# A change to a kernel

A Trainium2 kernel in raw Bass. Each change is traced through the code before it is run; then its result is given, and at the end why.

## The inputs

From the reference program:

~~~python
kernel_name = 'mk_xattn_ffn_d1_seqx_r8_e438d3'
~~~

The reference program's inputs, by name, type and shape:

~~~text
x: float32 [64, 64, 128]
ctx_1024: float32 [64, 64, 128]
mask_BxS2_ff1: float32 [64, 64]
L0_xattn_Wq: float32 [128, 128]
L0_xattn_bq: float32 [128]
L0_xattn_Wk: float32 [128, 128]
L0_xattn_bk: float32 [128]
L0_xattn_Wv: float32 [128, 128]
L0_xattn_bv: float32 [128]
L0_xattn_Wo: float32 [128, 128]
L0_xattn_bo: float32 [128]
L0_ffn_gate_w: float32 [128, 8]
L0_ffn_c_fc: float32 [8, 128, 512]
L0_ffn_fc_bias: float32 [8, 1, 512]
L0_ffn_c_proj: float32 [8, 512, 128]
L0_ffn_proj_bias: float32 [8, 1, 128]
~~~

## The kernel

This version passes the check below. Parts that the changes do not touch are left out, as marked.

~~~python
from contextlib import ExitStack
import concourse.bass as bass
import numpy as np
from concourse import mybir
F32 = mybir.dt.float32
F32R = mybir.dt.float32r
BF16 = mybir.dt.bfloat16
I32 = mybir.dt.int32
U32 = mybir.dt.uint32
ALU = mybir.AluOpType
ACT = mybir.ActivationFunctionType
AX = mybir.AxisListType
P = 128
TG = 4
NOWHERE = 1.0e6
EPS = 1e-5
def wait_before(engine, sem, value, met):
    if not isinstance(value, int):
        value = engine.compute_val(value)
    engine.wait_ge(met, 1)
    engine.wait_ge(sem, value)
def wait_later(engine, sem, value):
    if not isinstance(value, int) or value > 0:
        engine.wait_ge(sem, value)
class Chain:
    def __init__(self, engine, sem, per, turn):
        self.engine, self.sem, self.per, self.base, self.k = engine, sem, per, turn * per, 0
    def step(self, instruction):
        self.k += 1
        instruction.then_inc(self.sem, 1)
        self.engine.wait_ge(self.sem, self.base + self.k)
    def mark(self, instruction):
        self.k += 1
        instruction.then_inc(self.sem, 1)
    def end(self):
        assert self.k == self.per, (self.k, self.per)
def xattn_moe(nc, x, ctx_in, mask, wq, bq, wk, bk, wv, bv, wo, bo, gate_w, c_fc, fc_bias, c_proj, proj_bias, out):
    B, S, D = x.shape
    E, _, HID = c_fc.shape
    N = B * S
    H, DH = 16, D // 16
    PAIRS = H // 2
    GROUPS = N // (TG * P)
    TILES = N // P
    BG = TG * P // S
    TOK = TG * P
    CAP = int(1.25 * N * 2 / E)
    J = CAP // P
    HC = HID // P
    LINE = 2 * N
    ROW = D + 3
    SCALE = float(np.float32(1.0) / np.sqrt(np.float32(DH)))
    LOOPS = (GROUPS - 2) // 2
    assert S == 64 and D == P and CAP == J * P and GROUPS % 2 == 0 and E == 8
    x_v = x.rearrange("b s d -> (b s) d").rearrange("(t p) d -> p t d", p=P)
    ctx_v = ctx_in.rearrange("b s d -> (b s) d").rearrange("(t p) d -> p t d", p=P)
    out_v = out.rearrange("b s d -> (b s) d").rearrange("(t p) d -> p t d", p=P)
    lines = nc.dram_tensor("lines", [E * LINE, ROW], F32, kind="Internal").ap()
    lines_fill = lines.rearrange("(e l) r -> e l r", e=E)[:, N:N + CAP, :].rearrange("e (p j) r -> p e (j r)", p=P)
    out_rows = out.rearrange("b s d -> (b s) d")
    with ExitStack() as stack:
        def sb(name, shape, dt=F32):
            return stack.enter_context(nc.sbuf_tensor(name, shape, dt))
        def sem(name):
            return stack.enter_context(nc.semaphore(name))
        bank = [stack.enter_context(nc.psum_tensor(f"bank{i}", [P, 512], F32)) for i in range(8)]
        score_bank, pt_bank, r_bank, o_bank, misc_a, misc_b = bank[0:2], bank[2], bank[3], bank[4:6], bank[6], bank[7]
        ident = sb("ident", [P, P])
        mask_rows = sb("mask_rows", [P, B, S], BF16)
        three_ones = sb("three_ones", [P, P], BF16)
        before = sb("before", [P, P], BF16)
        all_ones = sb("all_ones", [P, P], BF16)
        iota8 = sb("iota8", [P, E])
        sign = sb("sign", [P, 2, E])
        number = sb("number", [P, TILES])
        slot = sb("slot", [P, J])
# ... lines 77 to 118 left out
        row = [sb(f"row{i}", [P, TG, ROW]) for i in range(2)]
        rows_at = [sb(f"rows_at{i}", [P, TG, 2], I32) for i in range(2)]
        stats2 = sb("stats2", [P, TG, 6])
        aggr2 = sb("aggr2", [P, TG, 2])
        rstd2 = sb("rstd2", [P, 4, TG])
        x2T = sb("x2T", [P, TOK])
        logits = sb("logits", [P, TG, E])
        best = sb("best", [P, TG, 8])
        best_at = sb("best_at", [P, TG, 8], U32)
        chosen = sb("chosen", [P, TG, 2, E], BF16)
        signed = sb("signed", [P, TG, 2, E], BF16)
        gap = sb("gap", [P, 3, TG])
        place = sb("place", [P, TG, 2, E])
        place_f = sb("place_f", [P, TG, 2])
        start_i = sb("start_i", [P, E], I32)
        n_first = sb("n_first", [P, E])
        n_all = sb("n_all", [P, E])
        first_f = sb("first_f", [P, E])
        xs = [sb(f"xs{i}", [P, J, ROW]) for i in range(2)]
        fc_s = [sb(f"fc_s{i}", [P, HID]) for i in range(2)]
        pj_s = [sb(f"pj_s{i}", [P, HC, D]) for i in range(2)]
        xsT = [[sb(f"xsT{i}_{part}", [P, CAP], F32R) for part in ("high", "low")] for i in range(2)]
        fc_r = [[sb(f"fc_r{i}_{part}", [P, HID], F32R) for part in ("high", "low")] for i in range(2)]
        hT = sb("hT", [P, HC, CAP])
        y_s = [k_blk[0][:, 0:3, :].rearrange("p a b -> p (a b)")[:, 0:CAP].rearrange("p (j d) -> p j d", d=D),
               k_blk[0][:, 4:7, :].rearrange("p a b -> p (a b)")[:, 0:CAP].rearrange("p (j d) -> p j d", d=D)]
        y_at = [sb(f"y_at{i}", [P, J], I32) for i in range(2)]
        slot_w = [sb(f"slot_w{i}", [P, J]) for i in range(2)]
        slot_t = sb("slot_t", [P, 4, J])
        fill = xs[0]
        names = """bo_loaded gate_loaded w_loaded wk_loaded small_loaded x_loaded0 x_loaded ctx_loaded0 ctx_loaded1 k_placed0 k_placed1 mask_placed stats_done ones_made
            consts_made fill_made filled setup v_bias_done out_bias_done heads_made inverted ln1_step rstd1_half rstd1_done rstd2_half centred
            xn_done xT_done cT_done k_done q_done v_done attn_done x2T_done logits_done ranks_done bias_done ffn_loaded keys_cleared0 keys_cleared1 values_cleared
            xT_copied cT_copied k_copied q_copied v_copied x2T_copied biased
            scores_done top_done shifted exp_done sum_step recip_done probsT_done probsT_copied
            heads_done recipT_copied o_scaled o_joined res_done ln2_step rstd2_done row_done
            route_step chosen_done gap_exp place_step scattered0 scattered1
            window_step start_done xs_loaded0 xs_loaded1 fc_loaded0 fc_loaded1 pj_loaded0 pj_loaded1
            xsT_done xsT_step xsT_split fc_step fc_split up_done gelu_done down_done slot_step y_done y_step y_scattered0 y_scattered1
            stored""".split()
        s = {n: sem(n) for n in names}
        x_loaded0, ln1_step = s["x_loaded0"], s["ln1_step"]
        ctx_loaded, k_placed = [s["ctx_loaded0"], s["ctx_loaded1"]], [s["k_placed0"], s["k_placed1"]]
        scattered, xs_loaded = [s["scattered0"], s["scattered1"]], [s["xs_loaded0"], s["xs_loaded1"]]
        fc_loaded, pj_loaded = [s["fc_loaded0"], s["fc_loaded1"]], [s["pj_loaded0"], s["pj_loaded1"]]
        piece_loaded = [sem(f"piece_loaded{i}") for i in range(2)]
        y_scattered = [s["y_scattered0"], s["y_scattered1"]]
        AHEAD = 2
        LN1_STEPS, LN2_STEPS, ROUTE_STEPS, PLACE_STEPS, WINDOW_STEPS, SLOT_STEPS = 7, 8, 11, 7, 6, 6
        MIDDLE = dict(logits=0, choose=1, exp_gap=2, cT=0, xT=1, k=1, q=2, join1=2, attn=3, v=4, ranks=2, place=3, residual=5,
                      join0=6, normalise2=6, x2T=7)
        LAST = dict(logits=0, choose=1, exp_gap=2, ranks=1, place=2, join1=1, attn=2, residual=4, normalise2=6, x2T=7,
                    join0=6)
        def groups(engine, body):
            body(0, 0, 0, True, False)
            body(1, 0, 1, False, False)
            with engine.Fori(1, GROUPS // 2 - 1) as i:
                body(2 * i, i, 0, False, False)
                body(2 * i + 1, i, 1, False, False)
            body(GROUPS - 2, GROUPS // 2 - 1, 0, False, False)
            body(GROUPS - 1, GROUPS // 2 - 1, 1, False, True)
        def experts(engine, body):
            body(0, 0, 0, False)
            body(1, 0, 1, False)
            with engine.Fori(1, E // 2 - 1) as i:
                body(2 * i, i, 0, False)
                body(2 * i + 1, i, 1, False)
            body(E - 2, E // 2 - 1, 0, False)
            body(E - 1, E // 2 - 1, 1, True)
        block = stack.enter_context(nc.Block())
        @block.sync
        def _(sp):
            def load_ctx(g, par):
                sp.dma_start(ctx_s[par][:, :, :], ctx_v[:, bass.ds(g * TG, TG), :]).then_inc(ctx_loaded[par], 16)
            def store_residual(g):
                wait_before(sp, s["res_done"], g + 1, s["consts_made"])
                sp.dma_start(out_v[:, bass.ds(g * TG, TG), :], res[:, bass.ds(g * TG, TG), :]).then_inc(s["stored"], 16)
            def place_keys(g, par):
                wait_before(sp, s["k_copied"], g + 1, s["consts_made"])
                for pair in range(PAIRS):
                    r = slice(2 * DH * pair, 2 * DH * (pair + 1))
                    sp.dma_start(k_blk[par][r, pair, :], kT[r, :]).then_inc(k_placed[par], 16)
# ... lines 201 to 215 left out
            def body(g, half, par, first, last):
                if not (last or first):
                    wait_before(sp, s["cT_done"], g, s["consts_made"])
                    load_ctx(g + 1, 1 - par)
                if not last:
                    if not first:
                        wait_before(sp, s["scores_done"], BG * g, s["consts_made"])
                    place_keys(g + 1, 1 - par)
                if not first:
                    store_residual(g - 1)
            groups(sp, body)
            store_residual(GROUPS - 1)
            def load_weights(e, par):
                sp.dma_start(fc_s[par][:, :], c_fc.rearrange("e d h -> d e h")[:, bass.ds(e, 1), :].rearrange("d e h -> d (e h)")
                             ).then_inc(fc_loaded[par], 16)
                sp.dma_start(pj_s[par][:, :, :], c_proj.rearrange("e (c p) d -> p e c d", p=P)[:, bass.ds(e, 1), :, :]
                             .rearrange("p e c d -> p (e c) d")).then_inc(pj_loaded[par], 16)
            def window_start(e):
                return sp.value_load(start_i[0:1, bass.ds(e, 1)], min_val=0, max_val=E * LINE - CAP)
            def load_window(par, start):
                sp.dma_start(xs[par][:, :, :].rearrange("p j r -> p (j r)"),
                             lines[bass.ds(start, CAP), :].rearrange("(p j) r -> p (j r)", p=P)).then_inc(xs_loaded[par], 16)
            load_weights(0, 0)
            load_weights(1, 1)
            sp.wait_ge(s["start_done"], 1)
            starts = [window_start(e) for e in range(2)]
            for par in range(2):
                sp.wait_ge(scattered[par], 16 * 2 * TG * GROUPS // 2)
            for i, (j0, j1) in enumerate(((0, 4), (4, 8), (8, J))):
                sp.dma_start(xs[0][:, j0:j1, :], lines[bass.ds(starts[0], CAP), :].rearrange("(p j) r -> p j r", p=P)[:, j0:j1, :]
                             ).then_inc(s["xs_loaded0"] if i == 2 else piece_loaded[i], 16)
            load_window(1, starts[1])
            with sp.Fori(0, E // 2 - 1) as i:
                for par in range(2):
                    e = 2 * i + par
                    wait_before(sp, s["down_done"], J * (e + 1), s["consts_made"])
                    load_weights(e + 2, par)
                    wait_before(sp, s["slot_step"], SLOT_STEPS * (e + 1), s["consts_made"])
                    wait_before(sp, s["xsT_done"], 3 * (e + 1), s["consts_made"])
                    load_window(par, window_start(e + 2))
            sp.wait_ge(s["stored"], 16 * GROUPS)
        @block.gpsimd
        def _(pool):
            pool.memset(ident[:, :], 0.0).then_inc(s["consts_made"], 1)
            pool.memset(before[:, :], 1.0).then_inc(s["consts_made"], 1)
            pool.wait_ge(s["consts_made"], 2)
            pool.affine_select(out=ident[:, :], in_=ident[:, :], compare_op=ALU.not_equal, fill=1.0, base=0,
                               pattern=[[-1, P]], channel_multiplier=1).then_inc(s["consts_made"], 1)
            pool.affine_select(out=before[:, :], in_=before[:, :], compare_op=ALU.is_gt, fill=0.0, base=0,
                               pattern=[[1, P]], channel_multiplier=-1).then_inc(s["consts_made"], 1)
            pool.memset(eps_t[:, :], EPS)
            pool.memset(minus_t[:, :], -1.0)
            pool.memset(half_t[:, :], -0.5).then_inc(s["consts_made"], 1)
            pool.wait_ge(s["consts_made"], 5)
            def rstd(variance, half, out_, n, gate, done):
                pool.tensor_tensor(half, variance, eps_t[:, 0:n], ALU.add).then_inc(s["rstd1_half"], 1)
                pool.wait_ge(s["rstd1_half"], gate)
                pool.tensor_tensor(out_, half, half_t[:, 0:n], ALU.pow).then_inc(done, 1)
            def normalise1(g, par, loop=True):
                wait_later(pool, s["xT_done"], g - 1)
                x_g = res[:, bass.ds(g * TG, TG), :]
                m, q = (a[:, bass.ds(g * TG, TG)].rearrange("p (t b) -> p t b", b=1).to_broadcast([P, TG, D]) for a in (mean1, rstd1))
                pool.tensor_tensor(xn[par][:, :, :], x_g, m, ALU.subtract).then_inc(s["centred"], 1)
                pool.wait_ge(s["centred"], g)
                pool.tensor_tensor(xn[par][:, :, :], xn[par][:, :, :], q, ALU.mult).then_inc(s["xn_done"], 1)
            def bias_residual(g, read=False):
                if not read:
                    wait_before(pool, s["centred"], g, s["consts_made"])
                r = res[:, bass.ds(g * TG, TG), :]
                pool.tensor_tensor(r, r, out_bias[:, :].rearrange("p (a d) -> p a d", a=1).to_broadcast([P, TG, D]), ALU.add).then_inc(s["biased"], 1)
            pool.memset(k_blk[0][:, :, :], 0.0).then_inc(s["keys_cleared0"], 1)
            pool.wait_ge(ln1_step, LN1_STEPS)
            rstd(ln[:, 1, 0:TG], ln[:, 2, 0:TG], ln[:, 3, 0:TG], TG, 1, s["rstd1_done"])
            for i in range(2):
                pool.memset(v_blk[i][:, :, :, :, :], 0.0).then_inc(s["values_cleared"], 1)
            pool.iota(iota8[:, :], pattern=[[1, E]], base=0, channel_multiplier=0, allow_small_or_imprecise_dtypes=True)
            pool.iota(next_row[:, :, :], pattern=[[1, 2], [LINE, E]], base=N - 1, channel_multiplier=0, allow_small_or_imprecise_dtypes=True)
            pool.iota(middle[:, :], pattern=[[LINE, E]], base=N, channel_multiplier=0, allow_small_or_imprecise_dtypes=True)
            pool.iota(number[:, :], pattern=[[P, TILES]], base=0, channel_multiplier=1, allow_small_or_imprecise_dtypes=True)
            pool.iota(slot[:, :], pattern=[[1, J]], base=0, channel_multiplier=J, allow_small_or_imprecise_dtypes=True)
            pool.memset(all_ones[:, :], 1.0)
            pool.memset(sign[:, 0, :], -1.0)
            pool.memset(sign[:, 1, :], 1.0).then_inc(s["consts_made"], 1)
            pool.wait_ge(s["setup"], 4)
            for i in range(3):
                pool.dma_start(mask_rows[i:i + 1, :, :], mask_p[:, i, :]).then_inc(s["mask_placed"], 16)
            pool.memset(k_blk[1][:, :, :], 0.0).then_inc(s["keys_cleared1"], 1)
            pool.memset(fill[:, :, :], 0.0).then_inc(s["fill_made"], 1)
            pool.wait_ge(s["fill_made"], 1)
            pool.memset(fill[:, :, D + 2:D + 3], NOWHERE).then_inc(s["fill_made"], 1)
            pool.wait_ge(ln1_step, 2 * LN1_STEPS)
            rstd(ln[:, 1, TG:TILES], ln[:, 2, TG:TILES], ln[:, 3, TG:TILES], TILES - TG, 2, s["rstd1_done"])
            pool.wait_ge(s["rstd1_done"], 2)
            normalise1(1, 1)
            def route(g, half, par, tiles=range(TG)):
                wait_before(pool, s["place_step"], PLACE_STEPS * (g + 1), s["consts_made"])
                for t in tiles:
                    for k in range(2):
                        pool.indirect_dma_start(
                            lines, bass.IndirectOffsetOnAxis(ap=rows_at[par][:, t, k:k + 1], axis=0), row[par][:, t, :], None,
                            bounds_check=E * LINE - 1, oob_is_err=False).then_inc(scattered[par], 16)
            def power2(g):
                pool.wait_ge(s["ln2_step"], LN2_STEPS * (g + 1))
                wait_later(pool, s["row_done"], g)
                pool.tensor_tensor(rstd2[:, 2, :], aggr2[:, :, 0], minus_t[:, :], ALU.mult)
                rstd(aggr2[:, :, 1], rstd2[:, 0, :], rstd2[:, 1, :], TG, g + 3, s["rstd2_half"])
                pool.wait_ge(s["rstd2_half"], g + 1)
                pool.tensor_tensor(rstd2[:, 3, :], rstd2[:, 1, :], rstd2[:, 2, :], ALU.mult).then_inc(s["rstd2_done"], 1)
            def spread(n, k):
                wait_later(pool, s["heads_done"], n - 1)
                pool.wait_ge(s["inverted"], n + 1)
                pool.tensor_tensor(recip_rows[k % 2][:, :, :, :].rearrange("p a h c -> p a (h c)"),
                                   recip[:, k % 4, :].rearrange("p (a b) -> p a b", b=1).to_broadcast([P, PAIRS, 2 * DH]),
                                   half_rows[:, :, :].rearrange("p (b h) c -> p b (h c)", b=1).to_broadcast([P, PAIRS, 2 * DH]),
                                   ALU.mult).then_inc(s["recip_done"], 1)
            def body(g, half, par, first, last):
                at = LAST if last else MIDDLE
# ... lines 333 to 372 left out
        def _(act):
            for i, b_ in enumerate((bq, bk, bv)):
                act.dma_start(cols[:, i:i + 1], b_.rearrange("(p a) -> p a", a=1)).then_inc(s["small_loaded"], 16)
            act.dma_start(mask_in[:, :], mask).then_inc(s["small_loaded"], 16)
            def copy(dst, src, done, **bias):
                act.activation(dst, src, ACT.Identity, **bias).then_inc(done, 1)
            def copy_cT(g):
                act.wait_ge(s["cT_done"], g + 1)
                wait_later(act, s["v_done"], g)
                copy(cT[:, :], misc_a[:, :], s["cT_copied"])
            def copy_xT(g):
                act.wait_ge(s["xT_done"], g + 1)
                wait_later(act, s["q_done"], g)
                copy(xT[:, :], misc_b[:, :], s["xT_copied"])
            def copy_k(g, half, par):
                act.wait_ge(s["k_done"], g + 1)
                wait_later(act, k_placed[1 - par], 16 * PAIRS * (half if par == 0 else half + 1))
                copy(kT[:, :], misc_a[:, :], s["k_copied"], bias=cols[:, 1:2])
            def copy_q(g, par):
                act.wait_ge(s["q_done"], g + 1)
                for h2 in range(2):
                    copy(q_blk[par][:, :, h2, :], misc_a[:, :].rearrange("p (b q) -> p b q", b=BG), s["q_copied"],
                         bias=q_bias[:, h2:h2 + 1], scale=q_scale[:, h2:h2 + 1])
            def copy_v(g, par):
                act.wait_ge(s["v_done"], g + 1)
                for pp in range(2):
                    r = slice(S * pp, S * (pp + 1))
                    copy(v_blk[par][r, :, :, pp, :].rearrange("k b j c -> k (b j) c"),
                         misc_a[r, :].rearrange("k (a c) -> k a c", c=2 * DH), s["v_copied"])
            def exp(n, k):
                act.wait_ge(s["shifted"], n + 1)
                act.activation(probs[k % 4][:, :, :], probs[k % 4][:, :, :], ACT.Exp).then_inc(s["exp_done"], 1)
            def copy_probsT(n, b, first):
                act.wait_ge(s["probsT_done"], n + 1)
                if not (first and b < 2):
                    act.wait_ge(s["heads_done"], n - 1)
                copy(pT[b % 2][:, :], pt_bank[:, :], s["probsT_copied"])
            def copy_recipT(quad, first):
                act.wait_ge(s["heads_done"], 4 * (quad + 1))
                if not first:
                    act.wait_ge(s["o_scaled"], quad)
                copy(rT[:, :], r_bank[:, :], s["recipT_copied"])
            def copy_x2T(g):
                act.wait_ge(s["x2T_done"], g + 1)
                wait_later(act, s["logits_done"], g)
                copy(x2T[:, :], misc_a[:, :], s["x2T_copied"])
            def normalise2(g, half, par):
                act.wait_ge(s["rstd2_done"], g + 1)
                wait_later(act, scattered[par], 16 * 2 * TG * half)
                for t in range(TG):
                    last = act.activation(row[par][:, t, 0:D], res[:, bass.ds(g * TG + t, 1), :].rearrange("p a d -> p (a d)"),
                                          ACT.Identity, bias=rstd2[:, 3, t:t + 1], scale=rstd2[:, 1, t:t + 1])
                last.then_inc(s["row_done"], 1)
            def exp_gap(g):
                act.wait_ge(s["chosen_done"], g + 1)
                act.activation(gap[:, 1, :], gap[:, 0, :], ACT.Exp).then_inc(s["gap_exp"], 1)
# ... lines 429 to 463 left out
                            copy_v(g + 1, 1 - par)
                    if not first:
                        if b == at["normalise2"]:
                            normalise2(g - 1, half if par == 1 else half - 1, 1 - par)
                        if b == at["x2T"]:
                            copy_x2T(g - 1)
            groups(act, body)
            copy_recipT(2 * GROUPS - 1, False)
            exp_gap(GROUPS - 2)
            normalise2(GROUPS - 1, GROUPS // 2 - 1, 1)
            copy_x2T(GROUPS - 1)
            exp_gap(GROUPS - 1)
            act.activation(gelu_of[:, :], half_t[:, 0:1], ACT.Gelu)
            def gelus(e, half, par, last):
                act.wait_ge(s["bias_done"], e + 1)
                for c in range(HC):
                    for i, (a, b) in enumerate(((0, 512), (512, 1024), (1024, CAP))):
                        act.wait_ge(s["up_done"], 3 * HC * e + 3 * c + i + 1)
                        act.activation(hT[:, c, a:b], bank[(3 * c + i) % 4][:, 0:b - a], ACT.Gelu,
                                       bias=fc_e[par][:, c:c + 1]).then_inc(s["gelu_done"], 1)
            experts(act, gelus)
        @block.vector
        def _(dve):
            v = nc.vector
            v.memset(mask_rows[:, :, :], 0.0).then_inc(s["setup"], 1)
            def ln1(t0, t1, turn):
                ch = Chain(dve, ln1_step, LN1_STEPS, turn)
                m, var, tmp = ln[:, 0, t0:t1], ln[:, 1, t0:t1], ln[:, 2, t0:t1]
                st = stats[:, t0:t1, :]
                ch.step(v.tensor_tensor(m, st[:, :, 1], st[:, :, 4], ALU.add))
                ch.step(v.tensor_scalar(m, m, 0.5, None, ALU.mult))
                ch.step(v.tensor_tensor(tmp, st[:, :, 1], m, ALU.subtract))
                ch.step(v.tensor_tensor(tmp, tmp, tmp, ALU.mult))
                ch.step(v.tensor_tensor(var, st[:, :, 2], st[:, :, 5], ALU.add))
                ch.step(v.tensor_scalar(var, var, 1.0 / D, None, ALU.mult))
                ch.step(v.tensor_tensor(var, var, tmp, ALU.add))
                ch.end()
            dve.wait_ge(x_loaded0, 16)
            for t in range(TG):
# ... lines 503 to 506 left out
            for t in range(TG):
                last = v.tensor_scalar(xn[0][:, t, :], res[:, t, :], mean1[:, t:t + 1], rstd1[:, t:t + 1], ALU.subtract, ALU.mult)
            last.then_inc(s["xn_done"], 1)
            dve.wait_ge(s["consts_made"], 5)
            v.reduce_sum(q_scale[:, :], ident[:, :].rearrange("p (a h d) -> p h a d", h=2, d=DH), AX.XY).then_inc(s["out_bias_done"], 1)
            dve.wait_ge(s["out_bias_done"], 1)
            v.tensor_scalar(q_scale[:, :], q_scale[:, :], SCALE, None, ALU.mult).then_inc(s["setup"], 1)
            dve.wait_ge(s["setup"], 2)
            dve.wait_ge(s["small_loaded"], 16 * 4)
            v.tensor_scalar(q_bias[:, :], q_scale[:, :], cols[:, 0:1], None, ALU.mult).then_inc(s["setup"], 1)
            mch = Chain(dve, s["window_step"], 6, 0)
            mch.step(v.tensor_scalar(mask_f[:, 0, :], mask_in[:, :], -1.0, 1.0, ALU.mult, ALU.add))
# ... lines 519 to 537 left out
            def top_of(n, k):
                dve.wait_ge(s["scores_done"], n + 1)
                sc = score_bank[k % 2][:, :].rearrange("p (a k) -> p a k", k=S)
                v.reduce_max(top[:, k % 4, :], sc, AX.X).then_inc(s["top_done"], 1)
            def shift(n, k):
                sc = score_bank[k % 2][:, :].rearrange("p (a k) -> p a k", k=S)
                wait_later(dve, s["probsT_done"], n - 3)
                dve.wait_ge(s["top_done"], n + 1)
                v.tensor_tensor(probs[k % 4][:, :, :], sc,
                                top[:, k % 4, :].rearrange("p (a b) -> p a b", b=1).to_broadcast([P, PAIRS, S]),
                                ALU.subtract).then_inc(s["shifted"], 1)
            def sums(n, k):
                dve.wait_ge(s["exp_done"], n + 1)
                v.reduce_sum(total[:, k % 4, :], probs[k % 4][:, :, :], AX.X).then_inc(s["sum_step"], 1)
            def invert(n, k):
                dve.wait_ge(s["sum_step"], n + 1)
                v.reciprocal(recip[:, k % 4, :], total[:, k % 4, :]).then_inc(s["inverted"], 1)
            def scale_heads(quad, q2):
                dve.wait_ge(s["recipT_copied"], quad + 1)
                v.tensor_tensor(o_mul[q2][:, :, :, :].rearrange("p b h q -> p (b h q)"), o_bank[q2][:, :], rT[:, :], ALU.mult).then_inc(s["o_scaled"], 1)
            def join_heads(quad, par, q2):
                dve.wait_ge(s["o_scaled"], quad + 1)
                v.tensor_tensor(oT[par][:, q2 * 256:(q2 + 1) * 256].rearrange("p (b q) -> p b q", b=4),
                                o_mul[q2][:, :, 0, :], o_mul[q2][:, :, 1, :], ALU.add).then_inc(s["o_joined"], 1)
            def residual(g):
                dve.wait_ge(s["attn_done"], g + 2)
                dve.wait_ge(s["biased"], g + 1)
                r = res[:, bass.ds(g * TG, TG), :]
                v.tensor_tensor(r, misc_b[:, :].rearrange("p (t d) -> p t d", t=TG), r, ALU.add).then_inc(s["res_done"], 1)
            def statistics(g):
                wait_before(dve, s["res_done"], g + 1, s["setup"])
                for t in range(TG):
                    v.bn_stats(stats2[:, t, :], res[:, bass.ds(g * TG + t, 1), :].rearrange("p a d -> p (a d)")).then_inc(s["ln2_step"], 1)
            def mean_variance(g):
                wait_before(dve, s["ln2_step"], LN2_STEPS * g + TG, s["setup"])
                for t in range(TG):
                    v.bn_aggr(aggr2[:, t, :], stats2[:, t, :]).then_inc(s["ln2_step"], 1)
            def read_logits(g):
                dve.wait_ge(s["logits_done"], g + 1)
                v.tensor_copy(logits[:, :, :].rearrange("p t e -> p (t e)"), misc_b[:, 0:TG * E]).then_inc(s["route_step"], 1)
            def best_logits(g):
                wait_before(dve, s["route_step"], ROUTE_STEPS * g + 1, s["setup"])
                for t in range(TG):
                    v.max(best[:, t, :], logits[:, t, :]).then_inc(s["route_step"], 1)
            def best_experts(g):
                wait_before(dve, s["route_step"], ROUTE_STEPS * g + 1 + TG, s["setup"])
                for t in range(TG):
                    v.max_index(best_at[:, t, :], best[:, t, :], logits[:, t, :]).then_inc(s["route_step"], 1)
            def choose(g):
                dve.wait_ge(s["route_step"], ROUTE_STEPS * g + 1 + 2 * TG)
                wait_later(dve, s["ranks_done"], g)
                v.tensor_tensor(chosen[:, :, :, :],
                                best_at[:, :, 0:2].rearrange("p t (k a) -> p t k a", a=1).to_broadcast([P, TG, 2, E]),
                                iota8[:, :].rearrange("p (a b e) -> p a b e", a=1, b=1).to_broadcast([P, TG, 2, E]),
                                ALU.is_equal).then_inc(s["route_step"], 1)
                v.tensor_tensor(gap[:, 0, :], best[:, :, 1], best[:, :, 0], ALU.subtract).then_inc(s["chosen_done"], 1)
            def sign_choice(g):
                dve.wait_ge(s["route_step"], ROUTE_STEPS * g + 2 + 2 * TG)
                v.tensor_tensor(signed[:, :, :, :].rearrange("p t k e -> p t (k e)"), chosen[:, :, :, :].rearrange("p t k e -> p t (k e)"),
                                sign[:, :, :].rearrange("p k e -> p (k e)").rearrange("p (a c) -> p a c", a=1).to_broadcast([P, TG, 2 * E]),
                                ALU.mult).then_inc(s["route_step"], 1)
            nr = next_row[:, :, :].rearrange("p k e -> p (k e)")
            def rows_by_expert(g, ranks=misc_b):
                dve.wait_ge(s["ranks_done"], g + 1)
                v.tensor_tensor(place[:, :, :, :].rearrange("p t k e -> p t (k e)"),
                                ranks[:, 0:TG * 2 * E].rearrange("p (t c) -> p t c", t=TG),
                                nr.rearrange("p (a c) -> p a c", a=1).to_broadcast([P, TG, 2 * E]), ALU.add).then_inc(s["place_step"], 1)
                dve.wait_ge(s["place_step"], PLACE_STEPS * g + 1)
                v.tensor_tensor(nr, ranks[:, TG * 2 * E:(TG + 1) * 2 * E], nr, ALU.add).then_inc(s["place_step"], 1)
            def rows_of_choice(g):
                v.tensor_tensor(place[:, :, :, :], place[:, :, :, :], chosen[:, :, :, :], ALU.mult).then_inc(s["place_step"], 1)
            def sum_rows(g):
                dve.wait_ge(s["place_step"], PLACE_STEPS * g + 3)
                v.reduce_sum(place_f[:, :, :], place[:, :, :, :], AX.X).then_inc(s["place_step"], 1)
                dve.wait_ge(s["gap_exp"], g + 1)
                v.tensor_scalar(gap[:, 2, :], gap[:, 1, :], 1.0, None, ALU.add).then_inc(s["place_step"], 1)
            def first_weight(g, par):
                dve.wait_ge(s["place_step"], PLACE_STEPS * g + 5)
                v.tensor_copy(rows_at[par][:, :, :], place_f[:, :, :])
                v.reciprocal(row[par][:, :, D], gap[:, 2, :]).then_inc(s["place_step"], 1)
            def second_weight(g, par):
                dve.wait_ge(s["place_step"], PLACE_STEPS * g + 6)
                v.tensor_copy(row[par][:, :, D + 2], number[:, bass.ds(g * TG, TG)])
                v.tensor_tensor(row[par][:, :, D + 1], row[par][:, :, D], gap[:, 1, :], ALU.mult).then_inc(s["place_step"], 1)
            def residual_at_once(g):
                residual(g)
                statistics(g)
                mean_variance(g)
            def choose_at_once(g):
                read_logits(g)
                best_logits(g)
                best_experts(g)
                choose(g)
                sign_choice(g)
            def place_at_once(g, par, ranks=misc_b):
                rows_by_expert(g, ranks)
                rows_of_choice(g)
                sum_rows(g)
                first_weight(g, par)
                second_weight(g, par)
# ... lines 638 to 707 left out
            choose(GROUPS - 2)
            sign_choice(GROUPS - 2)
            residual_at_once(GROUPS - 1)
            place_at_once(GROUPS - 2, 0, score_bank[0])
            choose_at_once(GROUPS - 1)
            place_at_once(GROUPS - 1, 1)
            wch = Chain(dve, s["window_step"], WINDOW_STEPS, 1)
            wch.step(v.tensor_scalar(first_f[:, :], middle[:, :], -float(CAP), None, ALU.add))
            wch.step(v.tensor_scalar(n_all[:, :], next_row[:, 0, :], 1.0, None, ALU.add))
            wch.step(v.tensor_tensor(first_f[:, :], first_f[:, :], n_all[:, :], ALU.max))
            v.tensor_copy(start_i[:, :], first_f[:, :]).then_inc(s["start_done"], 1)
            wch.step(v.tensor_tensor(n_first[:, :], middle[:, :], first_f[:, :], ALU.subtract))
            wch.step(v.tensor_tensor(n_all[:, :], next_row[:, 1, :], middle[:, :], ALU.subtract))
            wch.step(v.tensor_tensor(n_all[:, :], n_all[:, :], n_first[:, :], ALU.add))
            wch.end()
            def split_weights(e, half, par):
                high, low = (part[:, :] for part in fc_r[par])
                dve.wait_ge(fc_loaded[par], 16 * (half + 1))
                v.tensor_copy(high, fc_s[par][:, :]).then_inc(s["fc_step"], 1)
                v.tensor_copy(fc_e[par][:, :], fc_b[:, bass.ds(e * HC, HC)]).then_inc(s["bias_done"], 1)
                dve.wait_ge(s["fc_step"], e + 1)
                v.tensor_tensor(low, fc_s[par][:, :], high, ALU.subtract).then_inc(s["fc_split"], 1)
            def split_tokens(e, par, i):
                a, b = 512 * i, min(512 * (i + 1), CAP)
                high, low = (part[:, a:b] for part in xsT[par])
                dve.wait_ge(s["xsT_done"], 3 * e + i + 1)
                wait_later(dve, s["up_done"], 3 * HC * (e - 1))
                v.tensor_copy(high, bank[4 + i % 2][:, 0:b - a]).then_inc(s["xsT_step"], 1)
                dve.wait_ge(s["xsT_step"], 3 * e + i + 1)
                v.tensor_tensor(low, bank[4 + i % 2][:, 0:b - a], high, ALU.subtract).then_inc(s["xsT_split"], 1)
            def weigh(e, par, i):
                j0, j1 = 4 * i, min(4 * i + 4, J)
                n = j1 - j0
                dve.wait_ge(s["down_done"], J * e + j1)
                v.tensor_tensor(y_s[par][:, j0:j1, :], bank[6 + i % 2][:, 0:n * D].rearrange("p (j d) -> p j d", j=n),
                                pj_b[:, bass.ds(e, 1), :].to_broadcast([P, n, D]), ALU.add).then_inc(s["y_step"], 1)
                dve.wait_ge(s["y_step"], 3 * e + i + 1)
                v.tensor_tensor(y_s[par][:, j0:j1, :], y_s[par][:, j0:j1, :],
                                slot_w[par][:, j0:j1].rearrange("p (j a) -> p j a", a=1).to_broadcast([P, n, D]), ALU.mult).then_inc(s["y_done"], 1)
            def weigh_slots(e, half, par):
                wait_later(dve, y_scattered[par], 16 * J * half)
                if isinstance(e, int) and e == 0:
                    for piece in piece_loaded:
                        dve.wait_ge(piece, 16)
                dve.wait_ge(xs_loaded[par], 16 * (half + 1))
                w0, w1, num = (xs[par][:, :, D + i] for i in range(3))
                sel, diff, none = (slot_t[:, i, :] for i in range(3))
# ... lines 755 to 760 left out
                ch.mark(v.tensor_tensor(y_at[par][:, :], num, none, ALU.add))
                dve.wait_ge(s["slot_step"], ch.base + SLOT_STEPS)
                ch.end()
            def expert(e, half, par, last):
                weigh_slots(e, half, par)
                if not last:
                    nh = half if par == 0 else half + 1
                    split_weights(e + 1, nh, 1 - par)
                    split_tokens(e + 1, 1 - par, 0)
                    split_tokens(e + 1, 1 - par, 1)
                weigh(e, par, 0)
                if not last:
                    split_tokens(e + 1, 1 - par, 2)
                weigh(e, par, 1)
                weigh(e, par, 2)
# ... lines 776 to 781 left out
        def _(pe):
            mm = nc.tensor.matmul
            def transposed(dst, src, done):
                for t in range(TG):
                    last = nc.tensor.transpose(dst[:, t * P:(t + 1) * P], src[:, t, 0:D], ident[:, :])
                last.then_inc(done, 1)
            def task_cT(g, par, ctx_count):
                pe.wait_ge(ctx_loaded[par], 16 * ctx_count)
                transposed(misc_a, ctx_s[par], s["cT_done"])
            def task_xT(g, par):
                pe.wait_ge(s["xn_done"], g + 1)
                transposed(misc_b, xn[par], s["xT_done"])
            def task_k(g):
                pe.wait_ge(s["cT_copied"], g + 1)
                mm(misc_a[:, :], wk_s, cT[:, :], start=True, stop=True).then_inc(s["k_done"], 1)
            def task_q(g):
                pe.wait_ge(s["xT_copied"], g + 1)
                pe.wait_ge(s["k_copied"], g + 1)
                mm(misc_a[:, :], wq_s, xT[:, :], start=True, stop=True).then_inc(s["q_done"], 1)
            def task_v(g):
                pe.wait_ge(s["q_copied"], 2 * (g + 1))
                w = wv_s.rearrange("p (j a c) -> p j a c", a=2, c=2 * DH)
                for b in range(BG):
                    for pp in range(2):
                        last = mm(misc_a[S * pp:S * (pp + 1), b * S:(b + 1) * S].rearrange("k (j c) -> k j c", j=TG),
                                  cT[:, b * S:(b + 1) * S], w[:, :, pp, :], start=True, stop=True)
                last.then_inc(s["v_done"], 1)
            def task_attn(g, par):
                pe.wait_ge(s["o_joined"], 2 * (g + 1))
                for t in range(TG):
                    last = mm(misc_b[:, t * D:(t + 1) * D], oT[par][:, t * P:(t + 1) * P], wo_s, start=True, stop=True)
                last.then_inc(s["attn_done"], 1)
            def task_x2T(g, par):
                pe.wait_ge(s["row_done"], g + 1)
                transposed(misc_a, row[par], s["x2T_done"])
            def task_logits(g):
                pe.wait_ge(s["x2T_copied"], g + 1)
                pe.wait_ge(s["res_done"], g + 1)
                for t in range(TG):
                    for h in range(2):
                        last = mm(misc_b[S * h:S * (h + 1), t * E:(t + 1) * E], x2T[:, t * P + S * h:t * P + S * (h + 1)], gate_s[:, :],
                                  start=True, stop=True)
                last.then_inc(s["logits_done"], 1)
            def task_ranks(g, into=misc_b):
                pe.wait_ge(s["route_step"], ROUTE_STEPS * (g + 1))
                c = 2 * E
# ... lines 828 to 835 left out
            def scores(n, b, par):
                wait_later(pe, s["shifted"], n - 1)
                m = mask_rows[:, bass.ds(n, 1), :].to_broadcast([P, PAIRS, S])
                bank_ = score_bank[b % 2][:, :].rearrange("p (a k) -> p a k", k=S)
                mm(bank_, three_ones[:, :], m, start=True, stop=False)
                mm(bank_, q_blk[par][:, b, :, :].rearrange("p h q -> p (h q)"), k_blk[par][:, :, b * S:(b + 1) * S],
                   start=False, stop=True).then_inc(s["scores_done"], 1)
            def group_placed(half, par):
                pe.wait_ge(s["q_copied"], 2 * (2 * half + par + 1))
                pe.wait_ge(k_placed[par], 16 * PAIRS * (half + 1))
# ... lines 846 to 878 left out
            pe.wait_ge(s["small_loaded"], 16 * 4)
            mm(misc_b[:, 0:D], cols[:, 2:3].to_broadcast([P, P]), wo_s, start=True, stop=True).then_inc(s["attn_done"], 1)
            scores(AHEAD, AHEAD, 0)
            pe.wait_ge(s["gate_loaded"], 16)
# ... lines 883 to 930 left out
            groups(pe, body)
            heads(BG * GROUPS - 1, BG - 1, 1, None)
            g = GROUPS - 1
            task_logits(g - 1)
            pe.wait_ge(s["route_step"], ROUTE_STEPS * (g - 1) + 1)
            task_attn(g, 1)
            task_ranks(g - 1, score_bank[0])
            task_x2T(g, 1)
            task_logits(g)
            task_ranks(g)
            def slots_T(e, half, par, i):
                if isinstance(e, int) and e == 0 and i < 2:
                    pe.wait_ge(piece_loaded[i], 16)
                else:
                    pe.wait_ge(xs_loaded[par], 16 * (half + 1))
                wait_later(pe, s["xsT_split"], 3 * e + (1 if i == 2 else 0))
                for j in range(4 * i, min(4 * i + 4, J)):
                    last = nc.tensor.transpose(bank[4 + i % 2][:, (j - 4 * i) * P:(j - 4 * i + 1) * P], xs[par][:, j, 0:D], ident[:, :])
                last.then_inc(s["xsT_done"], 1)
            def up(e, par):
                pe.wait_ge(s["fc_split"], e + 1)
                for c in range(HC):
                    for i, (a, b) in enumerate(((0, 512), (512, 1024), (1024, CAP))):
                        u = 3 * c + i
                        if c == 0:
                            pe.wait_ge(s["xsT_split"], 3 * e + i + 1)
                        if u >= 4:
                            pe.wait_ge(s["gelu_done"], 3 * HC * e + u - 3)
                        for k, (w, t) in enumerate(((0, 0), (0, 1), (1, 0))):
                            last = mm(bank[u % 4][:, 0:b - a], fc_r[par][w][:, c * P:(c + 1) * P], xsT[par][t][:, a:b], start=k == 0, stop=k == 2)
                        last.then_inc(s["up_done"], 1)
            def down(e, par, tiles):
                for j in tiles:
                    if j % 4 == 0:
                        pe.wait_ge(s["gelu_done"], 3 * HC * (e + 1) - 2 + j // 4)
                    if j == 0:
                        wait_later(pe, s["y_step"], 3 * e)
                    if j == 8:
                        pe.wait_ge(s["y_step"], 3 * e + 1)
                    for c in range(HC):
                        last = mm(bank[6 + (j // 4) % 2][:, (j % 4) * D:(j % 4 + 1) * D], hT[:, c, j * P:(j + 1) * P], pj_s[par][:, c, :],
                                  start=c == 0, stop=c == HC - 1)
                    last.then_inc(s["down_done"], 1)
            def expert(e, half, par, last):
                nh = half if par == 0 else half + 1
                up(e, par)
                if not last:
                    slots_T(e + 1, nh, 1 - par, 0)
                    slots_T(e + 1, nh, 1 - par, 1)
                pe.wait_ge(pj_loaded[par], 16 * (half + 1))
                down(e, par, range(0, 4))
                if not last:
                    slots_T(e + 1, nh, 1 - par, 2)
                down(e, par, range(4, J))
            for i in range(3):
                slots_T(0, 0, 0, i)
            experts(pe, expert)
_INS = ["x", "ctx_1024", "mask_BxS2_ff1", "L0_xattn_Wq", "L0_xattn_bq", "L0_xattn_Wk", "L0_xattn_bk", "L0_xattn_Wv",
        "L0_xattn_bv", "L0_xattn_Wo", "L0_xattn_bo", "L0_ffn_gate_w", "L0_ffn_c_fc", "L0_ffn_fc_bias",
        "L0_ffn_c_proj", "L0_ffn_proj_bias"]
def kernel(**inputs):
    import concourse.bacc as bacc
    from concourse.bass_utils import run_bass_kernel_spmd
    nc = bacc.Bacc("TRN2", target_bir_lowering=False, num_devices=1)
    arrays, args = {}, []
    for name in _INS:
        a = np.ascontiguousarray(inputs[name])
        if name == "L0_ffn_fc_bias":
            e, _, h = a.shape
            a = np.ascontiguousarray(a.reshape(e * (h // P), P).T)
        arrays[f"in_{name}"] = a
        args.append(nc.dram_tensor(f"in_{name}", a.shape, mybir.dt.from_np(a.dtype), kind="ExternalInput").ap())
    shape = inputs["x"].shape
    args.append(nc.dram_tensor("out_x", shape, F32, kind="ExternalOutput").ap())
# ... lines 1005 to 1008 left out
~~~

## The check

Each version is built for the chip and then run in the instruction-level simulator with its race detector on. The run must end, and the outputs must be finite and agree with the reference within bounds. A version can fail by a data race, a semaphore race, a deadlock, NaN or inf, wrong values, a read of memory that it has not written, or a refusal by the build. The simulator fills memory that was never written with NaN and refuses most reads of bytes that still belong to an earlier tile. The race detector takes semaphore waits and drains, with what follows from them, as order. Queue order serves between TensorE's matmuls and transposes, except in the row-tile case below; on another engine it does not order a compute instruction's write after an earlier compute instruction's read, whatever the distance. It also counts as data races, when nothing orders them, two engines on one PSUM bank and 32-partition quadrant, reads included; two matmuls from different row tiles of one tiling mode into one bank and quadrant; and two Pool instructions in which different Q7 cores both read or both write the same 16 partitions, the cores being counted from each operand's start partition. A wait on an engine's compute instruction covers its earlier compute instructions. Most reads of SBUF or PSUM bytes last written under another tensor's name are refused, padding included.

## Change 1, to the kernel above

~~~diff
--- before.py
+++ after.py
@@ -46,6 +46,7 @@
     TOK = TG * P
     CAP = int(1.25 * N * 2 / E)
     J = CAP // P
+    SURE = 8
     HC = HID // P
     LINE = 2 * N
     ROW = D + 3
@@ -131,6 +132,10 @@
         place = sb("place", [P, TG, 2, E])
         place_f = sb("place_f", [P, TG, 2])
         start_i = sb("start_i", [P, E], I32)
+        long_bit = sb("long_bit", [P, E])
+        is_long = sb("is_long", [P, E])
+        long_f = sb("long_f", [P, 1])
+        long_i = sb("long_i", [P, 1], I32)
         n_first = sb("n_first", [P, E])
         n_all = sb("n_all", [P, E])
         first_f = sb("first_f", [P, E])
@@ -153,7 +158,7 @@
             scores_done top_done shifted exp_done sum_step recip_done probsT_done probsT_copied
             heads_done recipT_copied o_scaled o_joined res_done ln2_step rstd2_done row_done
             route_step chosen_done gap_exp place_step scattered0 scattered1
-            window_step start_done xs_loaded0 xs_loaded1 fc_loaded0 fc_loaded1 pj_loaded0 pj_loaded1
+            window_step long_step long_done start_done xs_loaded0 xs_loaded1 fc_loaded0 fc_loaded1 pj_loaded0 pj_loaded1
             xsT_done xsT_step xsT_split fc_step fc_split up_done gelu_done down_done slot_step y_done y_step y_scattered0 y_scattered1
             stored""".split()
         s = {n: sem(n) for n in names}
@@ -233,8 +238,8 @@
             def window_start(e):
                 return sp.value_load(start_i[0:1, bass.ds(e, 1)], min_val=0, max_val=E * LINE - CAP)
             def load_window(par, start):
-                sp.dma_start(xs[par][:, :, :].rearrange("p j r -> p (j r)"),
-                             lines[bass.ds(start, CAP), :].rearrange("(p j) r -> p (j r)", p=P)).then_inc(xs_loaded[par], 16)
+                sp.dma_start(xs[par][:, :, :], lines[bass.ds(start, CAP), :].rearrange("(j p) r -> p j r", p=P)
+                             ).then_inc(xs_loaded[par], 16)
             load_weights(0, 0)
             load_weights(1, 1)
             sp.wait_ge(s["start_done"], 1)
@@ -242,7 +247,7 @@
             for par in range(2):
                 sp.wait_ge(scattered[par], 16 * 2 * TG * GROUPS // 2)
             for i, (j0, j1) in enumerate(((0, 4), (4, 8), (8, J))):
-                sp.dma_start(xs[0][:, j0:j1, :], lines[bass.ds(starts[0], CAP), :].rearrange("(p j) r -> p j r", p=P)[:, j0:j1, :]
+                sp.dma_start(xs[0][:, j0:j1, :], lines[bass.ds(starts[0], CAP), :].rearrange("(j p) r -> p j r", p=P)[:, j0:j1, :]
                              ).then_inc(s["xs_loaded0"] if i == 2 else piece_loaded[i], 16)
             load_window(1, starts[1])
             with sp.Fori(0, E // 2 - 1) as i:
@@ -292,7 +297,9 @@
             pool.iota(next_row[:, :, :], pattern=[[1, 2], [LINE, E]], base=N - 1, channel_multiplier=0, allow_small_or_imprecise_dtypes=True)
             pool.iota(middle[:, :], pattern=[[LINE, E]], base=N, channel_multiplier=0, allow_small_or_imprecise_dtypes=True)
             pool.iota(number[:, :], pattern=[[P, TILES]], base=0, channel_multiplier=1, allow_small_or_imprecise_dtypes=True)
-            pool.iota(slot[:, :], pattern=[[1, J]], base=0, channel_multiplier=J, allow_small_or_imprecise_dtypes=True)
+            pool.iota(slot[:, :], pattern=[[P, J]], base=0, channel_multiplier=1, allow_small_or_imprecise_dtypes=True)
+            for e in range(E):
+                pool.memset(long_bit[:, e:e + 1], float(2 ** e))
             pool.memset(all_ones[:, :], 1.0)
             pool.memset(sign[:, 0, :], -1.0)
             pool.memset(sign[:, 1, :], 1.0).then_inc(s["consts_made"], 1)
@@ -476,10 +483,11 @@
             act.activation(gelu_of[:, :], half_t[:, 0:1], ACT.Gelu)
             def gelus(e, half, par, last):
                 act.wait_ge(s["bias_done"], e + 1)
-                for c in range(HC):
-                    for i, (a, b) in enumerate(((0, 512), (512, 1024), (1024, CAP))):
-                        act.wait_ge(s["up_done"], 3 * HC * e + 3 * c + i + 1)
-                        act.activation(hT[:, c, a:b], bank[(3 * c + i) % 4][:, 0:b - a], ACT.Gelu,
+                for i in range(3):
+                    a, b = 512 * i, min(512 * (i + 1), CAP)
+                    for c in range(HC):
+                        act.wait_ge(s["up_done"], 3 * HC * e + HC * i + c + 1)
+                        act.activation(hT[:, c, a:b], bank[c][:, 0:b - a], ACT.Gelu,
                                        bias=fc_e[par][:, c:c + 1]).then_inc(s["gelu_done"], 1)
             experts(act, gelus)
         @block.vector
@@ -720,6 +728,12 @@
             wch.step(v.tensor_tensor(n_all[:, :], next_row[:, 1, :], middle[:, :], ALU.subtract))
             wch.step(v.tensor_tensor(n_all[:, :], n_all[:, :], n_first[:, :], ALU.add))
             wch.end()
+            lch = Chain(dve, s["long_step"], 3, 0)
+            lch.step(v.tensor_scalar(is_long[:, :], n_all[:, :], float(SURE * P), None, ALU.is_gt))
+            lch.step(v.tensor_tensor(is_long[:, :], is_long[:, :], long_bit[:, :], ALU.mult))
+            lch.step(v.reduce_sum(long_f[:, :], is_long[:, :], AX.X))
+            lch.end()
+            v.tensor_copy(long_i[:, :], long_f[:, :]).then_inc(s["long_done"], 1)
             def split_weights(e, half, par):
                 high, low = (part[:, :] for part in fc_r[par])
                 dve.wait_ge(fc_loaded[par], 16 * (half + 1))
@@ -947,43 +961,61 @@
                 for j in range(4 * i, min(4 * i + 4, J)):
                     last = nc.tensor.transpose(bank[4 + i % 2][:, (j - 4 * i) * P:(j - 4 * i + 1) * P], xs[par][:, j, 0:D], ident[:, :])
                 last.then_inc(s["xsT_done"], 1)
-            def up(e, par):
-                pe.wait_ge(s["fc_split"], e + 1)
+            def up(e, par, i):
+                a, b = 512 * i, min(512 * (i + 1), CAP)
+                if i == 0:
+                    pe.wait_ge(s["fc_split"], e + 1)
+                pe.wait_ge(s["xsT_split"], 3 * e + i + 1)
                 for c in range(HC):
-                    for i, (a, b) in enumerate(((0, 512), (512, 1024), (1024, CAP))):
-                        u = 3 * c + i
-                        if c == 0:
-                            pe.wait_ge(s["xsT_split"], 3 * e + i + 1)
-                        if u >= 4:
-                            pe.wait_ge(s["gelu_done"], 3 * HC * e + u - 3)
-                        for k, (w, t) in enumerate(((0, 0), (0, 1), (1, 0))):
-                            last = mm(bank[u % 4][:, 0:b - a], fc_r[par][w][:, c * P:(c + 1) * P], xsT[par][t][:, a:b], start=k == 0, stop=k == 2)
-                        last.then_inc(s["up_done"], 1)
-            def down(e, par, tiles):
-                for j in tiles:
-                    if j % 4 == 0:
-                        pe.wait_ge(s["gelu_done"], 3 * HC * (e + 1) - 2 + j // 4)
-                    if j == 0:
-                        wait_later(pe, s["y_step"], 3 * e)
-                    if j == 8:
-                        pe.wait_ge(s["y_step"], 3 * e + 1)
+                    wait_later(pe, s["gelu_done"], 3 * HC * e + HC * (i - 1) + c + 1)
+                    for k, (w, t) in enumerate(((0, 0), (0, 1), (1, 0))):
+                        last = mm(bank[c][:, 0:b - a], fc_r[par][w][:, c * P:(c + 1) * P], xsT[par][t][:, a:b], start=k == 0, stop=k == 2)
+                    last.then_inc(s["up_done"], 1)
+            def down(e, par, i):
+                pe.wait_ge(s["gelu_done"], 3 * HC * e + HC * (i + 1))
+                if i == 0:
+                    wait_later(pe, s["y_step"], 3 * e)
+                if i == 2:
+                    pe.wait_ge(s["y_step"], 3 * e + 1)
+                for j in range(4 * i, min(4 * i + 4, J)):
                     for c in range(HC):
-                        last = mm(bank[6 + (j // 4) % 2][:, (j % 4) * D:(j % 4 + 1) * D], hT[:, c, j * P:(j + 1) * P], pj_s[par][:, c, :],
+                        last = mm(bank[6 + i % 2][:, (j % 4) * D:(j % 4 + 1) * D], hT[:, c, j * P:(j + 1) * P], pj_s[par][:, c, :],
                                   start=c == 0, stop=c == HC - 1)
                     last.then_inc(s["down_done"], 1)
+            def nothing(into, done, count):
+                for k in range(count):
+                    mm(into[:, 0:8], all_ones[:, :], all_ones[:, 0:8], start=True, stop=True).then_inc(done, 1)
+            def up_rest(e, par):
+                with pe.If((long_experts >> e) & 1):
+                    up(e, par, 2)
+                with pe.Else():
+                    pe.wait_ge(s["gelu_done"], 3 * HC * e + 2 * HC)
+                    nothing(bank[HC - 1], s["up_done"], HC)
+            def down_rest(e, par):
+                with pe.If((long_experts >> e) & 1):
+                    down(e, par, 2)
+                with pe.Else():
+                    pe.wait_ge(s["gelu_done"], 3 * HC * (e + 1))
+                    pe.wait_ge(s["y_step"], 3 * e + 1)
+                    nothing(bank[6], s["down_done"], J - SURE)
             def expert(e, half, par, last):
                 nh = half if par == 0 else half + 1
-                up(e, par)
+                up(e, par, 0)
+                up(e, par, 1)
                 if not last:
                     slots_T(e + 1, nh, 1 - par, 0)
                     slots_T(e + 1, nh, 1 - par, 1)
+                up_rest(e, par)
                 pe.wait_ge(pj_loaded[par], 16 * (half + 1))
-                down(e, par, range(0, 4))
+                down(e, par, 0)
                 if not last:
                     slots_T(e + 1, nh, 1 - par, 2)
-                down(e, par, range(4, J))
+                down(e, par, 1)
+                down_rest(e, par)
             for i in range(3):
                 slots_T(0, 0, 0, i)
+            pe.wait_ge(s["long_done"], 1)
+            long_experts = pe.value_load(long_i[0:1, 0:1], min_val=0, max_val=2 ** E - 1)
             experts(pe, expert)
 _INS = ["x", "ctx_1024", "mask_BxS2_ff1", "L0_xattn_Wq", "L0_xattn_bq", "L0_xattn_Wk", "L0_xattn_bk", "L0_xattn_Wv",
         "L0_xattn_bv", "L0_xattn_Wo", "L0_xattn_bo", "L0_ffn_gate_w", "L0_ffn_c_fc", "L0_ffn_fc_bias",
~~~

### Trace

**Step 1. The hunks in order.**
- `SURE = 8` is a new constant.
- `long_bit`, `is_long` ([P, E] F32), `long_f` ([P, 1] F32) and `long_i` ([P, 1] I32) are new SBUF tensors.
- Semaphores `long_step` and `long_done` are new.
- `load_window` and the three first pieces read `lines` as `(j p) r -> p j r`, not `(p j)`.
- Pool: the `slot` iota becomes `p + P*j`, and eight memsets fill `long_bit`.
- ACT: `gelus` loops i outside, c inside, and reads `bank[c]`.
- DVE: a three-step chain and a cast produce `long_i`.
- PE: `up` and `down` work per chunk i. `nothing`, `up_rest` and `down_rest` add a branch, `expert` is reordered, and PE loads `long_i` into a register.

**Step 2. Shapes.** Three pieces ending at J need J in 9..12. CAP is 0.3125 N, so N = 4096 gives CAP = 1280 and J = 10, with chunks of 512, 512 and 256. HC is HID/P; with HID = 4D it is 4, so `bank[c]` covers banks 0..3, the set `u % 4` covered. HC is fixed by the listed shape of `L0_ffn_c_fc`, [8, 128, 512]: HID is 512. An HC above 4 would put `bank[4]` against the transposes.

**Step 3. Window order.** Is each row still paired with its slot number? Tile j, partition p now holds window row 128j+p, and `slot[p,j]` = 128j+p. The scattered index comes from the same `xs` row through `num`, so it moves with the data. The fill writes identical rows everywhere, so its `(p j)` order is harmless. Parts of `weigh_slots` are left out, but its inputs agree with one another.

**Step 4. Does the short test cover every real row?** `n_all` = second-choice rows plus `n_first`, counted from the window start. First choices fill the window up to `middle` and second choices follow it, so real rows occupy slots 0..n_all-1. With n_all ≤ 1024 they all sit in j = 0..7. Rows beyond carry NOWHERE from the fill over `[N:N+CAP]`. With n_all > 1024 the bit is set and chunk 2 is computed. n_all = 1024 exactly needs no tile 8, and `is_gt` agrees.

**Step 5. The mask bits.** `long_bit` is written by Pool before the memset of `sign` whose `consts_made` increment is the sixth, the same interval as `iota8`. DVE has used `iota8` and `sign` throughout routing. DVE learns of these writes by waiting for later Pool instructions, as for `biased` in `residual`, which covers `long_bit` as well as its neighbours. `lch.step` waits after each op, `n_all` was waited for in `wch`, and the sum is at most 255, exact in fp32. The cast increments `long_done`, and PE waits for 1 before `value_load`. Each link has its wait.

**Step 6. up against gelu, long case, e = 0.** `up(0,0)`: the gelu waits are -3..0 and are skipped. up_done reaches 4. `up(0,1)`, c=0 waits gelu_done 1, and gelu c=0 waits up_done 1. `up(0,2)`, c=0 waits gelu_done 5, which is chunk 1 of bank 0. ACT chunk 2, c waits 0+8+c+1. At e = 1, `up(1,0)`, c=0 waits 12-4+1 = 9, the chunk 2 gelu of bank 0. At e = 7, c=3 waits 84-4+4 = 84. Each bank is reused only after its own reader.

**Step 7. up, short case.** PE waits gelu_done 12e+8, then writes `bank[3][:, 0:8]` four times. up_done 12e+9 releases gelu c=0, which reads bank 0 while PE touches bank 3, a different bank. Does gelu c=3 meet a later dummy? It waits 12e+12, the fourth and last. Its operand is eight dummy columns plus chunk 1 results, all written under the same name and finite. Two dummies in one bank are both TensorE from the same row tile, where queue order serves.

**Step 8. hT.** ACT writes `hT` for e+1 only after up_done above 12(e+1). PE issues that matmul after all of `down(e)`, and the Trainium skill's TensorE page says matmuls complete in program order. `down(e,i)` waits gelu_done 12e+4(i+1), exactly the four writes of its chunk.

**Step 9. down against weigh.** down_done grows by 4, 4 and 2. The dummies give J-SURE = 2, and range(8, 10) also gives 2. The short branch waits y_step 3e+1, after DVE's read of bank 6 for chunk 0. `weigh(e,2)` waits 10e+10, the last dummy. It reads `bank[6][:, 0:256]`: eight columns of 128.0 and the rest chunk 0 output, finite. By step 4 these rows go to NOWHERE. `weigh(e,1)` is on bank 7 and meets no dummy. `down(e+1,0)` waits y_step 3(e+1).

**Step 10. The wait lost in the short branch.** `up(e,2)` waited xsT_split 3e+3, and the Else branch does not. Does DVE rewrite `xsT[par]` chunk 2 unordered against its own earlier read in the `low` subtract? Before `up_rest(e)`, PE runs `slots_T(e+1, ..., 0)`, which waits xsT_split 3(e+1)+0 = 3e+3. DVE's writes for e+2 wait up_done 12(e+1), which follows. The chain survives. The last expert has no later rewrite.

**Step 11. Weight buffers.** `load_weights(e+2)` waits down_done 10(e+1). In the short case the second dummy comes after the wait gelu_done 12(e+1), so gelus of e have read `fc_e[par]` before DVE rewrites it behind `fc_loaded`. The matmuls reading `pj_s[par]` and `fc_r[par]` precede the dummies on PE.

**Step 12. Deadlock.** PE in expert e: up 0, up 1, transposes 0 and 1 of e+1, up_rest, down 0, transpose 2, down 1, down_rest. The transposes need window e+1, whose load waits down_done 10e, slot_step and xsT_done 3e, all from e-1. DVE splits 0 and 1 of e+1 before `weigh(e,0)`, needing those transposes and up_done 12e, which is from e-1. Split 2 needs transpose 2, which PE issues after down 0 and which waits only xsT_split 3e+4. `down(e,2)` waits y_step 3e+1 from `weigh(e,0)`. For e = 0, `long_done` comes from DVE before any wait on `up_done`. No cycle appears.

**Step 13. Legality.** `nothing` multiplies bf16 `all_ones` [P,P] by [P,8] into fp32 PSUM, K = 128, M = 128, legal sizes. `all_ones` shares the Pool prefix with the constants PE needs for ranks, although `task_ranks` is partly left out. Growth is about 72 bytes per partition before padding. The shift `long_experts >> e` with e an expression in the Fori, and `pe.If`/`pe.Else`, depend on the builder, and nothing printed settles them.

**Step 14. Weighing.** No printed line gives a race, miscount or unwritten read. The riskiest new access is the short branch's dummy write to bank 6, closed by `pe.wait_ge(s["y_step"], 3 * e + 1)`; beside it stands the missing split wait, closed by `slots_T`. The remaining doubt is the builder's handling of the shifted condition. The forecast is that the version passes.

Verdict before the run: it passes the check (chance of passing: 80 in 100).

### Result

The version passed the check.

## Why change 1 passed

A near version failed with a data race:

~~~text
PsumBankConflict: PSUM bank conflict (core 0): PE WRITE(bank0) and the earlier Activation READ(bank0) both use PSUM bank 0, partitions 0-31, and nothing orders them: the earlier instruction is Activation instruction #264 and engine PE is only synchronized with Activation instructions through #263.
Prior Instruction I-1794 : ACT Activation wait:S[up_done]>=9 out=[dt.float32@hT_set+1024:[[5120, 128], [1, 256]]] in=[dt.float32@bank0_set:[[512, 128], [1, 256]], dt.float32@fc_e0_set:[[4, 128], [1, 1]], 1, 0] func=ActivationFunctionType.Gelu  update:S[gelu_done]++1
[cut]
~~~

From that version to this one:

~~~diff
--- before.py
+++ after.py
@@ -968,6 +968,5 @@
                 pe.wait_ge(s["xsT_split"], 3 * e + i + 1)
                 for c in range(HC):
-                    if i > 0:
-                        pe.wait_ge(s["gelu_done"], 3 * HC * e + HC * (i - 1) + c + 1)
+                    wait_later(pe, s["gelu_done"], 3 * HC * e + HC * (i - 1) + c + 1)
                     for k, (w, t) in enumerate(((0, 0), (0, 1), (1, 0))):
                         last = mm(bank[c][:, 0:b - a], fc_r[par][w][:, c * P:(c + 1) * P], xsT[par][t][:, a:b], start=k == 0, stop=k == 2)
@@ -997,4 +996,5 @@
                     down(e, par, 2)
                 with pe.Else():
+                    pe.wait_ge(s["gelu_done"], 3 * HC * (e + 1))
                     pe.wait_ge(s["y_step"], 3 * e + 1)
                     nothing(bank[6], s["down_done"], J - SURE)
~~~

The weak place is the reuse of banks 0 to 3 from one expert to the next when an expert is short. `up_rest` then waits only for `gelu_done` 12e+8, yet four more gelus of chunk 2 still read `bank[c]`.

The message names the first of them for expert 0: `wait:S[up_done]>=9`, reading bank 0 and writing `hT_set+1024`, `[1, 256]`. PE was synchronized only through the instruction before it. The near version skipped the gelu wait at i = 0, and its `down_rest` Else branch waited only for `y_step`. The PE write is likely `up(1, 0)`, c = 0; the cut message does not name it.

Here `wait_later(pe, s["gelu_done"], 3 * HC * e + HC * (i - 1) + c + 1)` gives 12-4+1 = 9 there, exactly that gelu. `pe.wait_ge(s["gelu_done"], 3 * HC * (e + 1))` in the Else branch, 12 for e = 0, also precedes `up(1, 0)`. By the code either wait orders this pair; neither was run alone. The long branch has its own wait for 12 in `down(e, par, 2)`.

The deciding rule is the checker's, and the PSUM skill page agrees: two engines on one bank and quadrant must be ordered, reads included. In the kernel before change 1, `up` waited `gelu_done` up to 12e+8 and all of `down` up to 12(e+1), without a branch.

On a chip. No chip run of this version is shown, and a pass in the simulator leaves that open.

The trace in hindsight. The forecast was right. Step 6 decided it: it computed the i = 0 wait of expert 1 as 9 and matched it to the chunk 2 gelu of bank 0, the very reader in the near version's message. Step 11 also used the Else wait for 12(e+1), but for `fc_e`. Step 14 ranked the bank 6 dummy above this reuse. HC = 4, from step 2, fits the message: an `hT` row of 5120 is 4 times 1280. The pass settles that the builder takes the shifted condition with `pe.If`, doubted in step 13. Steps 3 and 13 leaned partly on left-out lines, and step 13 on builder behaviour.

To carry over. When a branch replaces matmuls by dummies that only keep a semaphore count, check that each PSUM bank's next writer, in the following expert too, still waits for the last reader on the other engine along the short path.
